# Multi-scale linear attention followed by normalised softmax attention on four images

A Trainium2 kernel in raw Bass, and a series of changes to it. Each change is traced through the code, then its result is given.

The kernel handles four images in turn, and while the second half of one image is worked on, the convolution and the first products of the next are already issued. The sync queue loads images and residuals and stores results; the scalar engine splits each image into a rounded part `hi`, and `split_lo` forms the remainder `lo`, so that the tensor engine can form products from the two parts. The tensor engine fills PSUM through two rotating sets of banks, four for `a_slot` and two for `d_slot`. Each slot has a fixed number in `A_AT` or `D_AT`, and the semaphores `a_full`, `a_free`, `d_full` and `d_free` count slots filled and drained. The depthwise convolution is shared between the vector engine, for the first image also the tensor engine, and a pair in which the scalar engine writes products into the ring `prod` and the pool adds them up, ordered by `prod_ready` and `conv_pool`.

## The inputs

The reference program's inputs, by name, type and shape:

~~~text
x: float32 [4, 256, 32, 32]
L0_conv_wq: float32 [256, 256]
L0_conv_wk: float32 [256, 256]
L0_conv_wv: float32 [256, 256]
L0_conv_dw_kernel: float32 [768, 1, 5, 5]
L0_conv_pw_kernel: float32 [768, 8, 1, 1]
L0_conv_proj_kernel: float32 [256, 512, 1, 1]
L0_conv_bn_gamma: float32 [256]
L0_conv_bn_beta: float32 [256]
L0_conv_bn_mean: float32 [256]
L0_conv_bn_var: float32 [256]
L1_conv_f_w: float32 [256, 256]
L1_conv_f_b: float32 [256]
L1_conv_g_w: float32 [256, 256]
L1_conv_g_b: float32 [256]
L1_conv_h_w: float32 [256, 256]
L1_conv_h_b: float32 [256]
L1_conv_o_w: float32 [256, 256]
L1_conv_o_b: float32 [256]
~~~

## The kernel

This version passes the check below. Parts that the changes do not touch are left out, as marked.

~~~python
from contextlib import ExitStack
import numpy as np
import concourse.bass as bass
from concourse import mybir
ALU = mybir.AluOpType
ACT = mybir.ActivationFunctionType
AX = mybir.AxisListType
F32 = mybir.dt.float32
F32R = mybir.dt.float32r
P = 128
B = 4
C = 256
SIDE = 32
N = SIDE * SIDE
CK = C // P
HALF = N // 2
NB = N // P
D = 8
HEADS = C // D
HPT = P // D
TILES = 3 * CK
TAPS = 5
PAD = TAPS // 2
ROW = SIDE + PAD
IMG = (SIDE + 2 * PAD) * ROW + PAD
IMG += -IMG % 4
KV0 = PAD * ROW
RB = -(-SIDE * ROW // P)
SCW = P + 1
ROW_BUFS = 3
PT_BUFS = 2
ATT_EPS = 1e-15
BN_EPS = 1e-5
NORM_EPS = 1e-5
NTAPS = TAPS * TAPS
MIDDLE = NTAPS // 2
TAP_ORDER = [MIDDLE] + [i for i in range(NTAPS) if i not in (MIDDLE, MIDDLE + 1)] + [MIDDLE + 1]
DVE_TILES = (2, 3, 0, 1)
POOL_TILES = (4, 5)
SHARED_TILE = 1
LATE = 10
SHARED_TAPS = 7
PROD_BUFS = 3
KV_TILES = (2, 4, 5, 3)
Q_TILES = (0, 1)
PE_TILE, PE_SHARED_TILE = 5, 0
PE_SHARED_TAPS = 10
PE_TAPS = [(PE_TILE, i) for i in range(NTAPS)] + [(PE_SHARED_TILE, i) for i in range(PE_SHARED_TAPS)]
PE_SHARED_END = (PE_SHARED_TILE, PE_SHARED_TAPS)
SHARED_AT = 32
CARRY = 18
def pool_order(taps):
    own = [(t, i) for i in range(NTAPS) for t in POOL_TILES]
    for i in range(SHARED_TAPS):
        own.insert(SHARED_AT + 2 * i, (SHARED_TILE, LATE + i))
    return [tap for tap in own if tap in taps]
LATE_SEQ = [(SHARED_TILE, i) for i in range(LATE)]
ALL_TAPS = [(t, i) for t in range(TILES) for i in range(NTAPS)]
POOL_SEQ = pool_order(ALL_TAPS)
FIRST_POOL_SEQ = pool_order([tap for tap in ALL_TAPS if tap not in PE_TAPS])
DVE_SEQ = [(t, i) for t in DVE_TILES for i in range(NTAPS) if (t, i) not in POOL_SEQ + LATE_SEQ]
DVE_TAPS, PRODUCTS = len(DVE_SEQ), len(POOL_SEQ)
KV_TAPS = sum(t not in Q_TILES for t, _ in DVE_SEQ)
assert DVE_SEQ.index(PE_SHARED_END) < DVE_TAPS - CARRY
POOL_STARTS = [(t, 0) for t in POOL_TILES] + [(SHARED_TILE, LATE)]
ADD_SEQ = [tap for tap in POOL_SEQ if tap not in POOL_STARTS]
FIRST_ADD_SEQ = [tap for tap in FIRST_POOL_SEQ if tap not in POOL_STARTS]
POOL_ADDS = len(ADD_SEQ)
TAPS_SCORES_PW, TAPS_DEN_PW, TAPS_SCORES_RAW, TAPS_DEN_RAW = 10, 4, 1, 0
TAPS_Q_PW = (2, 3)
TAPS_PROJ = (0, 1, 0, 0, 0, 0, 1, 2)
TAPS_HT = (0, 2, 0, 2)
TAPS_FOLD = (1, 0)
TAPS_T = (0, 2, 0, 1)
TAPS_Q_RAW = (0, 1)
TAPS_MAX = (2, 2, 2, 2, 2, 2, 0, 1, 0, 0)
TAPS_ATT = (0, 0, 4, 4, 2, 2, 3, 5, 2, 1)
LATES_PWKV = (2, 1, 0, 1, 0, 1, 0, 0)
LATES_RAWKV = (3, 0, 0, 1, 6, 4, 5, 1)
PRODUCTS_RAWKV = (0, 0, 0, 1, 0, 1, 0, 0)
PRODUCTS_PWQ = 2
PRODUCTS_RAWQ = (0, 0, 1, 1)
PRODUCTS_KVT = (0, 0, 1, 0, 0, 1, 1, 1, 2)
PRODUCTS_MB = 3
PRODUCTS_X1 = (2, 1, 2, 0)
PRODUCTS_X1T = (0, 2, 1, 0)
PRODUCTS_FOLD = 1
PRODUCTS_T = (1, 2, 0, 3)
PRODUCTS_EXP = (2, 3, 4, 1, 1, 2, 1, 0, 0, 1)
PRODUCTS_ATT = (1, 2, 2, 1, 1, 4, 3, 5, 0, 3)
RSTD_AT = (15, 15)
FIRST_TAPS = 65
FIRST_WEIGHTS = 24
FIRST_PRODUCTS_RAWKV = (0, 0, 0, 1, 2, 0, 0, 2)
FIRST_PRODUCTS_KVT = (0, 1, 0, 0, 0, 0, 0, 0, 0)
FIRST_PRODUCTS_RAWQ = (0, 0, 0, 2)
FIRST_PRODUCTS_CONV = (10, 7, 6)
FIRST_PRODUCTS_M = 18
A_BANKS = 4
D_BANKS = 2
A_RAWKV, A_RAWQ, A_KVT, A_PWQ, A_PWKV, A_X1T = 2 * len(KV_TILES), 2 * len(Q_TILES), RB, 2 * CK, NB, NB // 2
A_CONV = 2
D_BC, D_PROJ, D_T, D_HT = 2 * CK, 2 * CK, 2 * CK, NB // 2
UNITS = [(0, 0), (1, 0), (0, 1), (1, 1)]
QUARTERS = 4
QUARTER = N // QUARTERS
KD_STEP = HEADS + HPT
E_PAIR, T_PAIR = 0, 2
STORES = 4
def conv_seq_kernel(nc, x, wqkv, dw, pw, proj, bn, fgw, hw, ow, l1b, masks, out):
    with ExitStack() as ctx:
        def sb(name, shape, dt=F32):
            return ctx.enter_context(nc.sbuf_tensor(name, shape, dt))
        def sem(name):
            return ctx.enter_context(nc.semaphore(name))
        x_in = sb("x_in", [P, CK, N])
        hi = sb("hi", [P, CK, N], F32R)
        lo = sb("lo", [P, CK, N], F32R)
        t_hi = sb("t_hi", [P, CK, N], F32R)
        t_lo = sb("t_lo", [P, CK, N], F32R)
        raw = sb("raw", [P, TILES, IMG])
        conv = sb("conv", [P, TILES, N])
        rows = sb("rows", [P, ROW_BUFS, N])
        q_raw = sb("q_raw", [P, 2, CK, N])
        prod = sb("prod", [P, PROD_BUFS, N])
        pt = sb("pt", [P, PT_BUFS, NB, P])
        kt = sb("kt", [P, RB, C])
        vt = sb("vt", [P, RB, CK, SCW + 1])
        x1 = sb("x1", [P, CK, N])
        x1_t = sb("x1_t", [P, NB, C])
        ht = sb("ht", [P, NB, C])
        wqkv_hi = sb("wqkv_hi", [P, CK, TILES * P], F32R)
        wqkv_lo = sb("wqkv_lo", [P, CK, TILES * P], F32R)
        fg = sb("fg", [P, CK, C])
        fold_hi = sb("fold_hi", [P, CK, C], F32R)
        fold_lo = sb("fold_lo", [P, CK, C], F32R)
        pw_sb = sb("pw_sb", [P, TILES, P])
        proj_sb = sb("proj_sb", [P, 2 * CK, C])
        dw_sb = sb("dw_sb", [P, TILES, NTAPS])
        oh_w = sb("oh_w", [P, CK, C])
        mask_sb = sb("mask_sb", [P, 2 * P + HPT + CK * P])
        bn_sb = sb("bn_sb", [P, 4, CK])
        l1b_sb = sb("l1b_sb", [P, 4, CK])
        small = sb("small", [P, 16, 8])
        oh_b = sb("oh_b", [P, C])
        s_masked = sb("s_masked", [P, CK, P])
        s_t = sb("s_t", [P, CK, P])
        kd = sb("kd", [P, CK * KD_STEP])
        mb = sb("mb", [P, 2 * CK, C])
        den = sb("den", [P, QUARTER])
        stats = sb("stats", [P, CK, 2, 6])
        mv = sb("mv", [P, CK, 2])
        row_c = sb("row_c", [P, NB])
        late = rows[:, CK, :]
        qp = rows[:, 0:CK, :]
        ident = mask_sb[:, 0:P]
        mask_blk = mask_sb[:, P:2 * P]
        mask_head = mask_sb[:, 2 * P:2 * P + HPT]
        head_rows = mask_sb[:, 2 * P + HPT:].rearrange("p (h m) -> p h m", h=CK)
        raw_img = raw[:, :, 0:(SIDE + 2 * PAD) * ROW].rearrange("p t (y x) -> p t y x", x=ROW)
        wqkv_st = conv[:, 0:2, :].rearrange("p a n -> p (a n)")[:, 0:CK * TILES * P].rearrange(
            "p (k m) -> p k m", k=CK)
        fg_st = conv[:, 2, :].rearrange("p (w k m) -> p w k m", w=2, k=CK)
        hw_st = conv[:, 3, 0:CK * C].rearrange("p (k m) -> p k m", k=CK)
        ow_st = conv[:, 3, CK * C:].rearrange("p (k m) -> p k m", k=CK)
        gamma, beta, mean, var = (bn_sb[:, i, :] for i in range(4))
        f_b, g_b, h_b, o_b = (l1b_sb[:, i, :] for i in range(4))
        bn_ve, bn_scale, bn_shift, minus_half = (small[:, i, 0:CK] for i in range(4))
        neg_max, row_sum, row_rcp = (small[:, i, :] for i in (5, 6, 7))
        u_b, row_v, row_c0 = small[:, 11, 0:CK], small[:, 11, CK:2 * CK], small[:, 11, 2 * CK:2 * CK + 1]
        rstd_mean, rstd_v, rstd_mean_v, t_b = (small[:, i, 0:CK] for i in range(12, 16))
        ones = small[:, 4, 0:1]
        stat_ve, stat_rstd = (small[:, i, 0:CK] for i in (8, 9))
        bn_tmp = small[:, 10, 0:CK]
        ps = ctx.enter_context(nc.psum_tensor("ps", [P, 8, 512], F32))
        acc = ps[:, 6:8, :].rearrange("p a n -> p (a n)").rearrange("p (y x) -> p y x", x=SIDE)
        qkv_loaded = sem("qkv_loaded")
        conv_loaded = sem("conv_loaded")
        w_loaded = sem("w_loaded")
        x_loaded = sem("x_loaded")
        res_loaded = sem("res_loaded")
        stored = sem("stored")
        weights_hi = sem("weights_hi")
        weights_lo = sem("weights_lo")
        constants_set = sem("constants_set")
        images_cleared = sem("images_cleared")
        bn_ve_ready = sem("bn_ve_ready")
        bn_rstd_ready = sem("bn_rstd_ready")
        bn_ready = sem("bn_ready")
        diagonals_ready = sem("diagonals_ready")
        oh_full = sem("oh_full")
        oh_w_ready = sem("oh_w_ready")
        fg_full = sem("fg_full")
        fg_ready = sem("fg_ready")
        vec_full = sem("vec_full")
        vec_ready = sem("vec_ready")
        hi_ready = sem("hi_ready")
        lo_ready = sem("lo_ready")
        a_full = sem("a_full")
        a_free = sem("a_free")
        d_full = sem("d_full")
        d_free = sem("d_free")
        den_ready = sem("den_ready")
# ... lines 204 to 224 left out
        CONV_LOADS, W_LOADS = 16 * 3, 16 * 6
        A_AT, D_AT = {}, {}
        def lay_out(table, units, b, at):
            for name, n in units:
                table[name, b] = at
                at += n
            return at
# ... lines 232 to 234 left out
        A_FIRST, D_FIRST = a_end, d_end
        for b_ in range(B):
# ... lines 237 to 245 left out
            d_end = lay_out(D_AT, [("sc_raw", nx)], b_ + 1, d_end)
            d_end = lay_out(D_AT, [("proj", D_PROJ), ("ht", D_HT), ("fold", 1), ("row", 1), ("t", D_T)], b_, d_end)
            d_end = lay_out(D_AT, [("den_raw", nx), ("bc_raw", D_BC * nx)], b_ + 1, d_end)
            d_end = lay_out(D_AT, [("v", NB)], b_, d_end)
        def dve_count(b, n):
            return DVE_TAPS * b + n
        def product_count(b, n):
            return len(FIRST_POOL_SEQ) + (PRODUCTS + LATE) * b - PRODUCTS + n
        def add_count(b, n):
            return len(FIRST_ADD_SEQ) + (POOL_ADDS + LATE - 1) * b - POOL_ADDS + n
        def late_product_count(b, n):
            return product_count(b, PRODUCTS) + n
        def late_add_count(b, n):
            return add_count(b, POOL_ADDS) + n
        def a_bank(slot):
            return ps[:, slot % A_BANKS, :]
        def d_bank(slot):
            return ps[:, 4 + slot % D_BANKS, :]
        def split_lo(engine, b):
            for h in range(2):
                engine.wait_ge(hi_ready, 2 * b + h + 1)
                cols = slice(h * HALF, (h + 1) * HALF)
                engine.tensor_tensor(lo[:, :, cols], x_in[:, :, cols], hi[:, :, cols].bitcast(F32),
                                     ALU.subtract).then_inc(lo_ready, 1)
        def shift(i):
            return TAP_ORDER[i] // TAPS - PAD, TAP_ORDER[i] % TAPS - PAD
        def weight(t, i):
            return dw_sb[:, t, TAP_ORDER[i]:TAP_ORDER[i] + 1]
        def tap_view(t, i):
            dy, dx = shift(i)
            o = (PAD + dy) * ROW + PAD + dx
            return raw[:, t, o:o + SIDE * ROW].rearrange("p (y x) -> p y x", x=ROW)[:, :, 0:SIDE]
        def image_drained(b, t):
            return (A_AT["raw_q", b] + 2 * (Q_TILES.index(t) + 1) if t in Q_TILES
                    else A_AT["raw_kv", b] + 2 * (KV_TILES.index(t) + 1))
        def conv_read(b, t):
            return A_AT["pwq", b] + A_PWQ if t in Q_TILES else A_AT["pwkv", b] + A_PWKV
        def inner(image, i):
            dy, dx = shift(i)
            return image[:, max(0, -dy):SIDE - max(0, dy), max(0, -dx):SIDE - max(0, dx)]
        def square(image):
            return image.rearrange("p (y x) -> p y x", x=SIDE)
        def diagonal(t, i):
            n = PE_TAPS.index((t, i))
            for buffer in (conv[:, PE_SHARED_TILE, :], ht[:, 0:4, :].rearrange("p a c -> p (a c)"),
                           ht[:, 4:8, :].rearrange("p a c -> p (a c)"), x1[:, 0, :], x1[:, 1, :]):
                if n < N // P:
                    return buffer[:, n * P:(n + 1) * P]
                n -= N // P
        block = ctx.enter_context(nc.Block())
        @block.sync
        def _(sp):
            def load_x(b):
                sp.dma_start(x_in[:], x[b]).then_inc(x_loaded, 16)
            def load_residual(b):
                sp.dma_start(x1[:], x[b]).then_inc(res_loaded, 16)
            sp.dma_start(wqkv_st, wqkv).then_inc(qkv_loaded, 16)
            load_x(0)
            sp.dma_start(mask_sb[:], masks).then_inc(conv_loaded, 16)
            sp.dma_start(dw_sb[:], dw).then_inc(conv_loaded, 16)
            sp.dma_start(bn_sb[:], bn).then_inc(conv_loaded, 16)
            sp.dma_start(l1b_sb[:], l1b).then_inc(w_loaded, 16)
            sp.dma_start(fg_st, fgw).then_inc(w_loaded, 16)
            sp.dma_start(hw_st, hw).then_inc(w_loaded, 16)
            sp.dma_start(ow_st, ow).then_inc(w_loaded, 16)
            sp.dma_start(pw_sb[:], pw).then_inc(w_loaded, 16)
            sp.dma_start(proj_sb[:], proj).then_inc(w_loaded, 16)
            sp.wait_ge(lo_ready, 2)
            load_x(1)
            sp.wait_ge(a_free, A_FIRST)
            load_residual(0)
            for b in range(B):
                if b + 2 < B:
                    sp.wait_ge(lo_ready, 2 * (b + 2))
                    load_x(b + 2)
                if b + 1 < B:
                    sp.wait_ge(d_full, D_AT["row", b] + 1)
                    load_residual(b + 1)
                for q in range(STORES):
                    blocks = slice(q * NB // STORES, (q + 1) * NB // STORES)
                    sp.wait_ge(d_free, D_AT["v", b] + (q + 1) * NB // STORES)
                    sp.dma_start(out[b][:, blocks, :], x1_t[:, blocks, :]).then_inc(stored, 16)
            sp.wait_ge(stored, 16 * STORES * B)
        @block.tensor
        def _(pe):
            def a_slot(slot):
                if slot >= A_BANKS:
                    pe.wait_ge(a_free, slot - A_BANKS + 1)
                return a_bank(slot)
            def d_slot(slot):
                if slot >= D_BANKS:
                    pe.wait_ge(d_free, slot - D_BANKS + 1)
                return d_bank(slot)
            def split_product(dst, terms, before_lo=lambda: None):
                for k, (lh, ll, rh, rl) in enumerate(terms):
                    pe.matmul(dst, lh, rh, start=(k == 0), stop=False)
                    pe.matmul(dst, ll, rh, start=False, stop=False)
                before_lo()
                for k, (lh, ll, rh, rl) in enumerate(terms):
                    mm = pe.matmul(dst, lh, rl, start=False, stop=(k == len(terms) - 1))
                return mm
            def raw_qkv(b, slot, tiles):
                for u in range(2 * len(tiles)):
                    t, h = tiles[u // 2], u % 2
                    if u < 2:
                        pe.wait_ge(lo_ready, 2 * b + h + 1)
                    cols = slice(h * HALF, (h + 1) * HALF)
                    split_product(a_slot(slot + u), [
                        (wqkv_hi[:, k, t * P:(t + 1) * P], wqkv_lo[:, k, t * P:(t + 1) * P],
                         hi[:, k, cols], lo[:, k, cols]) for k in range(CK)]).then_inc(a_full, 1)
            def kv_transposes(b):
                pe.wait_ge(a_free, A_AT["raw_kv", b] + A_RAWKV)
                for j in range(A_KVT):
                    dst = a_slot(A_AT["kvt", b] + j)
                    for t in range(CK, TILES):
                        c0 = (t - CK) * P
                        mm = pe.transpose(dst[:, c0:c0 + P], raw[:, t, KV0 + j * P:KV0 + (j + 1) * P], ident)
                    mm.then_inc(a_full, 1)
# ... lines 364 to 379 left out
            def scores(slot, kv_done, blocks):
                pe.wait_ge(a_free, kv_done)
                dst = d_slot(slot)
                for h in range(CK):
                    for j in range(blocks):
                        mm = pe.matmul(dst[:, h * C:h * C + SCW], kt[:, j, h * P:(h + 1) * P],
                                       vt[:, j, h, 0:SCW], start=(j == 0), stop=(j == blocks - 1))
                mm.then_inc(d_full, 1)
            def score_transposes(slot, scores_slot):
                pe.wait_ge(d_free, scores_slot + 1)
                dst = a_slot(slot)
                for h in range(CK):
                    mm = pe.transpose(dst[:, h * P:(h + 1) * P], s_masked[:, h, :], ident)
                mm.then_inc(a_full, 1)
            def denominators(slot, scores_slot, q, q_done):
                pe.wait_ge(d_free, scores_slot + 1)
                pe.wait_ge(a_free, q_done)
                dst = d_slot(slot)
                for h in range(CK):
                    for g in range(QUARTERS):
                        mm = pe.matmul(dst[HEADS * g:HEADS * (g + 1), 0:QUARTER], kd[:, HEADS * h:HEADS * (h + 1)],
                                       q[:, h, g * QUARTER:(g + 1) * QUARTER], start=(h == 0), stop=(h == CK - 1))
                mm.then_inc(d_full, 1)
            def fused_weights(slot, st_slot, kind):
                pe.wait_ge(a_free, st_slot + 1)
                dst = a_slot(slot)
                for h in range(CK):
                    mm = pe.matmul(dst[:, h * C:(h + 1) * C], s_t[:, h, :], proj_sb[:, CK * kind + h, :],
                                   start=True, stop=True)
                mm.then_inc(a_full, 1)
            def spread_denominators(slot, dens, h):
                pe.wait_ge(den_ready, dens)
                banks = [d_slot(slot + 2 * h + i) for i in range(2)]
                for i in range(2):
# ... lines 414 to 420 left out
                    if i == 0:
                        mm.then_inc(bc_part, 1)
                mm.then_inc(d_full, 2)
            def energy(b, i):
                if i > 0:
                    pe.wait_ge(exp_done, NB * b + i)
                q = slice(i * P, (i + 1) * P)
                steps = [(t_hi[:, k, q], m[:, k]) for k in range(CK) for m in (hi, lo)]
                steps += [(t_lo[:, k, q], hi[:, k]) for k in range(CK)]
                for s, (lhs, m) in enumerate(steps):
                    for h in range(2):
                        mm = pe.matmul(ps[:, E_PAIR + h, :], lhs, m[:, h * HALF:(h + 1) * HALF],
                                       start=(s == 0), stop=(s == len(steps) - 1))
                mm.then_inc(e_full, 1)
            def p_transposes(b, i):
                pe.wait_ge(exp_done, NB * b + i + 1)
                for u in range(2):
                    if i > 0:
                        pe.wait_ge(t_free, 16 * b + 2 * (i - 1) + u + 1)
                    for j in range(4):
                        key = (4 * u + j) * P
                        mm = pe.transpose(ps[:, T_PAIR + u, j * P:(j + 1) * P], rows[:, i % ROW_BUFS, key:key + P],
                                          ident)
                    mm.then_inc(t_full, 1)
            def values(b, i):
                pe.wait_ge(t_free, 16 * b + 2 * (i + 1))
                dst = d_slot(D_AT["v", b] + i)
                for j in range(NB):
                    mm = pe.matmul(dst[:, 0:C], pt[:, i % PT_BUFS, j, :], ht[:, j, :],
                                   start=(j == 0), stop=(j == NB - 1))
                mm.then_inc(d_full, 1)
            def output_weights(b, u):
                pe.wait_ge(x1_hi, D_PROJ * b + (CK if u < D_HT // 2 else D_PROJ))
                dst = d_slot(D_AT["ht", b] + u)
                for i in range(2):
                    n = slice((2 * u + i) * P, (2 * u + i + 1) * P)
                    for k in range(CK):
                        mm = pe.matmul(dst[:, i * C:(i + 1) * C], x1[:, k, n], oh_w[:, k, :],
                                       start=(k == 0), stop=(k == CK - 1))
                mm.then_inc(d_full, 1)
            def body(b):
                with_next = b + 1 < B
# ... lines 463 to 499 left out
                for u, (c, h) in enumerate(UNITS):
                    dst = d_slot(D_AT["proj", b] + u)
                    for k in range(2 * CK):
                        q = q_raw[:, b % 2] if k < CK else qp
                        mm = pe.matmul(dst, mb[:, k, c * P:(c + 1) * P], q[:, k % CK, h * HALF:(h + 1) * HALF],
                                       start=(k == 0), stop=(k == 2 * CK - 1))
                    mm.then_inc(d_full, 1)
                if with_next:
                    score_transposes(A_AT["st_raw", b + 1], D_AT["sc_raw", b + 1])
# ... lines 509 to 513 left out
                output_weights(b, 3)
                pe.wait_ge(x1_hi, D_PROJ * (b + 1))
                for u in range(A_X1T):
                    dst = a_slot(A_AT["x1t", b] + u)
# ... lines 518 to 523 left out
                for c in range(CK):
                    pe.wait_ge(rstd_ready, CK * b + c + 1)
                    for k in range(CK):
                        mm = pe.matmul(dst[:, k * C + c * P:k * C + (c + 1) * P],
                                       stat_rstd[:, c:c + 1].to_broadcast([P, P]), ident, start=True, stop=True)
                mm.then_inc(d_full, 1)
                dst = d_slot(D_AT["row", b])
                pe.wait_ge(stat_products, b + 1)
# ... lines 532 to 538 left out
                for i in range(NB):
                    for k in range(CK):
                        mm = pe.matmul(dst[:, i:i + 1], x1[:, k, i * P:(i + 1) * P], rstd_v[:, k:k + 1],
                                       start=(k == 0), stop=(k == CK - 1))
                mm.then_inc(d_full, 1)
                pe.wait_ge(d_free, D_AT["fold", b] + 1)
                for u, (c, h) in enumerate(UNITS):
                    cols, m = slice(h * HALF, (h + 1) * HALF), slice(c * P, (c + 1) * P)
                    split_product(d_slot(D_AT["t", b] + u),
                                  [(fold_hi[:, k, m], fold_lo[:, k, m], hi[:, k, cols], lo[:, k, cols])
                                   for k in range(CK)]).then_inc(d_full, 1)
                if with_next:
                    denominators(D_AT["den_raw", b + 1], D_AT["sc_raw", b + 1], q_raw[:, (b + 1) % 2],
                                 A_AT["raw_q", b + 1] + A_RAWQ)
                pe.wait_ge(a_free, A_AT["x1t", b] + A_X1T)
# ... lines 554 to 585 left out
            for m in range(CK):
                cols = slice(m * P, (m + 1) * P)
                for k in range(CK):
                    pe.matmul(ps[:, 4, cols], h_b[:, k:k + 1].to_broadcast([P, P]), ow_st[:, k, cols],
                              start=(k == 0), stop=False)
                pe.matmul(ps[:, 4, cols], o_b[:, m:m + 1].to_broadcast([P, P]), ident, start=False, stop=True)
            vec = ps[:, 4, C:C + 5]
            for m in range(CK):
                cols = slice(m * P, (m + 1) * P)
                for k in range(CK):
                    mm = pe.matmul(vec[:, m:m + 1], fg_st[:, 1, k, cols], f_b[:, k:k + 1],
                                   start=(k == 0), stop=(k == CK - 1))
                for k in range(CK):
                    mm = pe.matmul(vec[:, CK + m:CK + m + 1], fg_st[:, 0, k, cols], g_b[:, k:k + 1],
                                   start=(k == 0), stop=(k == CK - 1))
            for k in range(CK):
                mm = pe.matmul(vec[:, 2 * CK:2 * CK + 1], f_b[:, k:k + 1].to_broadcast([P, P]), g_b[:, k:k + 1],
                               start=(k == 0), stop=(k == CK - 1))
            mm.then_inc(vec_full, 1)
            kv_transposes(0)
            raw_qkv(0, A_AT["raw_q", 0], Q_TILES)
            pe.wait_ge(a_free, A_AT["raw_q", 0] + A_RAWQ)
            pe.wait_ge(diagonals_ready, 1)
            diagonal_conv(A_AT["conv", 0], PE_TILE, NTAPS)
            diagonal_conv(A_AT["conv_shared", 0], PE_SHARED_TILE, PE_SHARED_TAPS)
            pe.wait_ge(vec_ready, 1)
            scores(D_AT["sc_raw", 0], A_AT["kvt", 0] + A_KVT, RB)
            score_transposes(A_AT["st_raw", 0], D_AT["sc_raw", 0])
            denominators(D_AT["den_raw", 0], D_AT["sc_raw", 0], q_raw[:, 0], A_AT["raw_q", 0] + A_RAWQ)
            fused_weights(A_AT["mb_raw", 0], A_AT["st_raw", 0], 0)
            for h in range(CK):
                spread_denominators(D_AT["bc_raw", 0], 1, h)
            for b in range(B):
                body(b)
        @block.scalar
        def _(act):
            def split_x(b):
                act.wait_ge(x_loaded, 16 * (b + 1))
                for h in range(2):
                    cols = slice(h * HALF, (h + 1) * HALF)
                    act.activation(hi[:, :, cols], x_in[:, :, cols], ACT.Copy).then_inc(hi_ready, 1)
            def raw_qkv(b, slot, tiles, products):
                for u in range(2 * len(tiles)):
                    t, h = tiles[u // 2], u % 2
                    act.wait_ge(a_full, slot + u + 1)
                    src = a_bank(slot + u)
                    if t < CK:
                        act.activation(q_raw[:, b % 2, t, h * HALF:(h + 1) * HALF], src, ACT.Relu)
                    y0 = PAD + h * SIDE // 2
                    act.copy(raw_img[:, t, y0:y0 + SIDE // 2, PAD:PAD + SIDE],
                             src.rearrange("p (y x) -> p y x", x=SIDE)).then_inc(a_free, 1)
                    products(u)
            def conv_products(b, first, last):
                seq, adds = (POOL_SEQ, ADD_SEQ) if b else (FIRST_POOL_SEQ, FIRST_ADD_SEQ)
                for n in range(first, min(last, len(seq))):
                    t, i = seq[n]
                    if (t, i) in POOL_STARTS:
                        act.wait_ge(a_free, image_drained(b, t))
                        if b:
                            act.wait_ge(a_full, conv_read(b - 1, t))
                        dst, part = conv[:, t, :], False
                    else:
                        m = adds.index((t, i))
                        if b:
                            act.wait_ge(conv_pool, add_count(b, max(m - PROD_BUFS + 1, 0)))
                        elif m >= PROD_BUFS:
                            act.wait_ge(conv_pool, m - PROD_BUFS + 1)
                        dst, part = prod[:, m % PROD_BUFS, :], True
                    product(dst, t, i, part)
            def product(dst, t, i, part):
                dst, view = square(dst), tap_view(t, i)
                if part:
                    dst, view = inner(dst, i), inner(view, i)
                act.activation(dst, view, ACT.Copy, scale=weight(t, i)).then_inc(prod_ready, 1)
            def late_products(b, first, last):
                for n in range(first, min(last, LATE)):
                    if n > 0:
                        act.wait_ge(conv_pool, late_add_count(b, max(n - PROD_BUFS, 0)))
                    product(late if n == 0 else prod[:, (n - 1) % PROD_BUFS, :], *LATE_SEQ[n], n > 0)
            def keys_values(slot, units, products):
                for j in range(units):
                    act.wait_ge(a_full, slot + j + 1)
                    src = a_bank(slot + j)
                    act.activation(kt[:, j, :], src[:, 0:C], ACT.Relu)
                    act.copy(vt[:, j, :, 0:P], src[:, C:2 * C].rearrange("p (h d) -> p h d", h=CK)).then_inc(a_free, 1)
                    products(j)
            def score_transposes(slot):
                act.wait_ge(a_full, slot + 1)
                act.copy(s_t[:], a_bank(slot)[:, 0:C].rearrange("p (h m) -> p h m", h=CK)).then_inc(a_free, 1)
            def fused_weights(slot, kind):
                act.wait_ge(a_full, slot + 1)
                act.copy(mb[:, CK * kind:CK * (kind + 1), :],
                         a_bank(slot).rearrange("p (h m) -> p h m", h=CK)).then_inc(a_free, 1)
            def diagonal_conv(slot, t):
                for h in range(A_CONV):
                    act.wait_ge(a_full, slot + h + 1)
                    act.copy(conv[:, t, h * HALF:(h + 1) * HALF], a_bank(slot + h)).then_inc(a_free, 1)
            def body(b):
                with_next = b + 1 < B
                done, late_done = [0], [0]
                def lates(n):
                    late_products(b, late_done[0], late_done[0] + n)
                    late_done[0] += n
                def products(n):
                    if with_next and n:
                        lates(LATE)
                        conv_products(b + 1, done[0], done[0] + n)
                        done[0] += n
                def spread(counts):
                    return lambda u: products(counts[u])
# ... lines 696 to 709 left out
                if with_next:
                    act.wait_ge(conv_dve, dve_count(b, DVE_TAPS))
                    act.wait_ge(conv_pool, late_add_count(b, LATE - 1))
                    raw_qkv(b + 1, A_AT["raw_q", b + 1], Q_TILES, spread(PRODUCTS_RAWQ))
                    act.wait_ge(d_full, D_AT["sc_pw", b] + 1)
                    keys_values(A_AT["kvt", b + 1], A_KVT, spread(PRODUCTS_KVT))
                act.wait_ge(res_loaded, 16 * (b + 1))
# ... lines 717 to 721 left out
                for u, (c, h) in enumerate(UNITS):
                    cols = slice(h * HALF, (h + 1) * HALF)
                    act.wait_ge(x1_ready, D_PROJ * b + u + 1)
                    act.copy(x1[:, c, cols], d_bank(D_AT["proj", b] + u))
                    act.activation(hi[:, c, cols], d_bank(D_AT["proj", b] + u), ACT.Copy).then_inc(x1_hi, 1)
                    products(PRODUCTS_X1[u])
                if with_next:
# ... lines 729 to 739 left out
                act.activation(fold_hi[:], d_bank(D_AT["fold", b]).rearrange("p (k m) -> p k m", k=CK),
                               ACT.Copy).then_inc(fold_hi_ready, 1)
                products(PRODUCTS_FOLD)
                act.wait_ge(d_free, D_AT["row", b] + 1)
                for u, (c, h) in enumerate(UNITS):
                    act.wait_ge(d_full, D_AT["t", b] + u + 1)
                    act.activation(t_hi[:, c, h * HALF:(h + 1) * HALF], d_bank(D_AT["t", b] + u),
                                   ACT.Identity, bias=t_b[:, c:c + 1]).then_inc(t_hi_ready, 1)
                    products(PRODUCTS_T[u])
                def exps(i):
                    act.wait_ge(max_ready, NB * b + i + 1)
                    if i >= ROW_BUFS:
                        act.wait_ge(t_full, 16 * b + 2 * (i - ROW_BUFS) + 2)
                    act.activation(rows[:, i % ROW_BUFS, :],
                                   ps[:, E_PAIR:E_PAIR + 2, :].rearrange("p a n -> p (a n)"), ACT.Exp,
                                   bias=neg_max[:, i:i + 1], accum_out=row_sum[:, i:i + 1]).then_inc(exp_done, 1)
                def transposed(i):
                    if i >= PT_BUFS:
                        act.wait_ge(d_full, D_AT["v", b] + i - PT_BUFS + 1)
                    for u in range(2):
                        act.wait_ge(t_full, 16 * b + 2 * i + u + 1)
                        act.copy(pt[:, i % PT_BUFS, 4 * u:4 * u + 4, :],
                                 ps[:, T_PAIR + u, :].rearrange("p (j q) -> p j q", j=4)).then_inc(t_free, 1)
# ... lines 763 to 772 left out
            act.wait_ge(qkv_loaded, 16)
            act.activation(wqkv_hi[:], wqkv_st, ACT.Copy).then_inc(weights_hi, 1)
            split_x(0)
            done = [0]
            def products(n):
                conv_products(0, done[0], done[0] + n)
                done[0] += n
# ... lines 780 to 802 left out
        def _(dve):
            steps = [0]
            def step(op):
                op.then_inc(dve_step, 1)
                steps[0] += 1
                dve.wait_ge(dve_step, steps[0])
            def tap(dst, t, i, before=acc):
                w = weight(t, i)
                if before is None:
                    return dve.tensor_scalar(dst, tap_view(t, i), w, None, ALU.mult)
                view = tap_view(t, i)
                if dst is before:
                    view, dst, before = (inner(a, i) for a in (view, dst, before))
                return dve.scalar_tensor_tensor(dst, view, w, before, ALU.mult, ALU.add)
# ... lines 817 to 842 left out
            def scores(slot):
                dve.wait_ge(d_full, slot + 1)
                src = d_bank(slot).rearrange("p (h c) -> p h c", h=CK)
                dve.tensor_tensor(s_masked[:], src[:, :, 0:P], mask_blk.unsqueeze(1).to_broadcast([P, CK, P]), ALU.mult)
                heads = kd.rearrange("p (h g) -> p h g", g=KD_STEP)[:, :, 0:HPT]
                dve.tensor_tensor(heads, mask_head.unsqueeze(1).to_broadcast([P, CK, HPT]),
                                  src[:, :, P:P + 1].to_broadcast([P, CK, HPT]), ALU.mult).then_inc(d_free, 1)
            def denominators(slot):
                dve.wait_ge(d_full, slot + 1)
                dve.tensor_scalar(den[:], d_bank(slot)[:, 0:QUARTER], ATT_EPS, None, ALU.add).then_inc(d_free, 1)
                dve.wait_ge(d_free, slot + 1)
                dve.reciprocal(den[:], den[:]).then_inc(den_ready, 1)
            def scaled_queries(slot, q, t):
                for h in range(2):
                    u = 2 * t + h
                    cols = slice(h * HALF, (h + 1) * HALF)
                    dve.wait_ge(d_full, slot + u + 1)
                    dve.tensor_tensor(q[:, t, cols], q[:, t, cols], d_bank(slot + u), ALU.mult).then_inc(d_free, 1)
            def body(b):
                with_next = b + 1 < B
                done = [0]
                def taps(n):
                    if with_next:
                        last = min(done[0] + n, DVE_TAPS - CARRY)
                        conv_taps(b + 1, done[0], last)
                        done[0] = last
# ... lines 869 to 880 left out
                for u, (c, h) in enumerate(UNITS):
                    cols = slice(h * HALF, (h + 1) * HALF)
                    bank = d_bank(D_AT["proj", b] + u)
                    dve.wait_ge(d_full, D_AT["proj", b] + u + 1)
                    dve.scalar_tensor_tensor(bank, bank, bn_scale[:, c:c + 1], x1[:, c, cols],
                                             ALU.mult, ALU.add).then_inc(x1_ready, 1)
                    taps(TAPS_PROJ[2 * u])
                    dve.wait_ge(x1_hi, D_PROJ * b + u + 1)
                    op = dve.bn_stats(stats[:, c, h, :], x1[:, c, cols])
                    if h == 1:
# ... lines 891 to 897 left out
                for u in range(D_HT):
                    s = D_AT["ht", b] + u
                    if u == D_HT // 2:
# ... lines 901 to 903 left out
                        dve.tensor_tensor(rstd_mean_v, rstd_mean, row_v, ALU.mult).then_inc(stat_products, 1)
                    dve.wait_ge(d_full, s + 1)
                    dve.tensor_tensor(ht[:, 2 * u:2 * u + 2, :], d_bank(s).rearrange("p (i c) -> p i c", i=2),
                                      oh_b[:].unsqueeze(1).to_broadcast([P, 2, C]), ALU.add).then_inc(d_free, 1)
                    taps(TAPS_HT[u])
                s = D_AT["fold", b]
                folded = d_bank(s).rearrange("p (k m) -> p k m", k=CK)
                dve.wait_ge(d_full, s + 1)
                for k in range(CK):
                    op = dve.scalar_tensor_tensor(folded[:, k, :], fg[:, k, :], stat_rstd[:, k:k + 1], folded[:, k, :],
# ... lines 914 to 918 left out
                s = D_AT["row", b]
                dve.wait_ge(d_full, s + 1)
                bank = d_bank(s)
                step(dve.tensor_tensor(t_b, u_b, bank[:, NB:NB + CK], ALU.subtract))
# ... lines 923 to 936 left out
                for i in range(NB + 2):
# ... lines 938 to 951 left out
                    if i >= 2:
                        s = D_AT["v", b] + i - 2
                        dve.wait_ge(d_full, s + 1)
                        dve.wait_ge(rcp_ready, NB * b + i - 1)
                        dve.scalar_tensor_tensor(x1_t[:, i - 2, :], d_bank(s)[:, 0:C], row_rcp[:, i - 2:i - 1],
# ... lines 957 to 991 left out
        def _(pool):
            def rstd(b, c):
                pool.wait_ge(var_ready, CK * b + c + 1)
                pool.tensor_tensor(stat_rstd[:, c:c + 1], stat_ve[:, c:c + 1], minus_half[:, c:c + 1],
                                   ALU.pow).then_inc(rstd_ready, 1)
            def add(total, m, i):
                total, product = inner(square(total), i), inner(square(prod[:, m % PROD_BUFS, :]), i)
                pool.tensor_tensor(total, total, product, ALU.add).then_inc(conv_pool, 1)
            def conv_adds(b, first, last):
                seq, adds = (POOL_SEQ, ADD_SEQ) if b else (FIRST_POOL_SEQ, FIRST_ADD_SEQ)
                for m in range(first, min(last, len(adds))):
                    t, i = adds[m]
                    n = seq.index((t, i)) + 1
                    pool.wait_ge(prod_ready, product_count(b, n) if b else n)
                    if (t, i - 1) in adds:
                        before = adds.index((t, i - 1)) + 1
                        pool.wait_ge(conv_pool, add_count(b, before) if b else before)
                    add(conv[:, t, :], m, i)
            def late_adds(b):
                for m in range(LATE - 1):
                    pool.wait_ge(prod_ready, late_product_count(b, m + 2))
                    if m > 0:
                        pool.wait_ge(conv_pool, late_add_count(b, m))
                    add(late, m, LATE_SEQ[m + 1][1])
            pool.memset(raw[:], 0.0).then_inc(images_cleared, 1)
            pool.wait_ge(constants_set, 1)
            pool.wait_ge(bn_ve_ready, 1)
            pool.tensor_tensor(bn_tmp, bn_ve, minus_half, ALU.pow).then_inc(bn_rstd_ready, 1)
            conv_adds(0, 0, 4)
            split_lo(pool, 1)
            conv_adds(0, 4, POOL_ADDS)
            for b in range(B):
                late_adds(b)
                if b + 1 < B:
                    conv_adds(b + 1, 0, RSTD_AT[0])
                rstd(b, 0)
                if b + 1 < B:
                    conv_adds(b + 1, RSTD_AT[0], RSTD_AT[1])
                rstd(b, 1)
                if b + 1 < B:
                    conv_adds(b + 1, RSTD_AT[1], POOL_ADDS)
                if b + 2 < B:
                    split_lo(pool, b + 2)
def _partitioned(a, rows):
    return np.ascontiguousarray(np.moveaxis(a.reshape(rows, P, *a.shape[1:]), 0, 1))
def kernel(x, L0_conv_wq, L0_conv_wk, L0_conv_wv, L0_conv_dw_kernel, L0_conv_pw_kernel, L0_conv_proj_kernel,
# ... lines 1038 to 1051 left out
    head_rows = np.tile(np.kron(np.eye(HEADS), np.ones((1, D))), (QUARTERS, 1))
# ... lines 1053 to 1070 left out
    ins = [nc.dram_tensor(n, v.shape, mybir.dt.from_np(v.dtype), kind="ExternalInput").ap() for n, v in arrays.items()]
    out = nc.dram_tensor("out_dram", (B, P, NB, C), F32, kind="ExternalOutput").ap()
# ... lines 1073 to 1078 left out
~~~

## The check

Each version is built for the chip and then run in the instruction-level simulator with its race detector on. The run must end, and the outputs must be finite and agree with the reference within bounds. A version can fail by a data race (a PSUM bank conflict among them), a semaphore race, a deadlock, NaN or inf, wrong values, a read of memory that it has not written, or a refusal by the build. The simulator fills memory that was never written with NaN and refuses most reads of bytes that still belong to an earlier tile.

## Change 1, to the kernel above

~~~diff
--- before.py
+++ after.py
@@ -316,7 +316,7 @@
             load_residual(0)
             for b in range(B):
                 if b + 2 < B:
-                    sp.wait_ge(lo_ready, 2 * (b + 2))
+                    sp.wait_ge(d_full, D_AT["proj", b] + D_PROJ)
                     load_x(b + 2)
                 if b + 1 < B:
                     sp.wait_ge(d_full, D_AT["row", b] + 1)
~~~

The change makes the in-loop `load_x(b + 2)` on the sync queue wait for `d_full` at the end of the `proj` units of batch `b` instead of for `lo_ready`. Two things are to be checked: whether that `d_full` count is reached only after `split_x(b + 1)` and `split_lo` have read `x_in`, and whether the tensor engine can reach it without `x[b + 2]` being loaded.

`split_lo` for batch b + 1 adds to `lo_ready` only after `engine.wait_ge(hi_ready, 2 * b + h + 1)`, so a `lo_ready` of 2(b + 2) covers both readers of `x_in`. In the layout `("sc_raw", nx)` of batch b + 1 stands before `("proj", D_PROJ)` of batch b. The tensor engine adds to `d_full` in slot order, and the Trainium skill's TensorE page says that matmuls complete in program order, so the awaited count includes the scores of b + 1. Those need `kt` and `vt`, hence `kv_transposes`, which waits for `a_free` to pass the `raw_kv` slots of b + 1. `raw_qkv` fills those slots, and its units 0 and 1 wait for `lo_ready` 2(b + 1) + 1 and 2(b + 2). Both readers have finished.

The loop loads only for b = 0 and b = 1. Up to `proj` of batch b the tensor engine needs `x[b]` and `x[b + 1]`; `x[1]` is loaded before the loop and `x[2]` in trip 0. On the scalar engine `split_x(b + 2)` must come after the `proj` loop of batch b, which overwrites `hi`, and the pool reaches `split_lo(pool, b + 2)` last in trip b. The queue's next wait, for `D_AT["row", b] + 1`, lies after `proj` in the same layout, so the new wait closes no circle.

Verdict: it passes the check.

Result: the version passed the check.

## Change 2, on top of change 1

~~~diff
--- before.py
+++ after.py
@@ -40,7 +40,7 @@
 SHARED_TILE = 1
 LATE = 10
 SHARED_TAPS = 7
-PROD_BUFS = 3
+PROD_BUFS = 5
 KV_TILES = (2, 4, 5, 3)
 Q_TILES = (0, 1)
 PE_TILE, PE_SHARED_TILE = 5, 0
@@ -113,7 +113,6 @@
             return ctx.enter_context(nc.sbuf_tensor(name, shape, dt))
         def sem(name):
             return ctx.enter_context(nc.semaphore(name))
-        x_in = sb("x_in", [P, CK, N])
         hi = sb("hi", [P, CK, N], F32R)
         lo = sb("lo", [P, CK, N], F32R)
         t_hi = sb("t_hi", [P, CK, N], F32R)
@@ -177,7 +176,7 @@
         qkv_loaded = sem("qkv_loaded")
         conv_loaded = sem("conv_loaded")
         w_loaded = sem("w_loaded")
-        x_loaded = sem("x_loaded")
+        x_loaded = [sem("x_even_loaded"), sem("x_odd_loaded")]
         res_loaded = sem("res_loaded")
         stored = sem("stored")
         weights_hi = sem("weights_hi")
@@ -265,7 +264,7 @@
             for h in range(2):
                 engine.wait_ge(hi_ready, 2 * b + h + 1)
                 cols = slice(h * HALF, (h + 1) * HALF)
-                engine.tensor_tensor(lo[:, :, cols], x_in[:, :, cols], hi[:, :, cols].bitcast(F32),
+                engine.tensor_tensor(lo[:, :, cols], q_raw[:, b % 2, :, cols], hi[:, :, cols].bitcast(F32),
                                      ALU.subtract).then_inc(lo_ready, 1)
         def shift(i):
             return TAP_ORDER[i] // TAPS - PAD, TAP_ORDER[i] % TAPS - PAD
@@ -296,7 +295,7 @@
         @block.sync
         def _(sp):
             def load_x(b):
-                sp.dma_start(x_in[:], x[b]).then_inc(x_loaded, 16)
+                sp.dma_start(q_raw[:, b % 2], x[b]).then_inc(x_loaded[b % 2], 16)
             def load_residual(b):
                 sp.dma_start(x1[:], x[b]).then_inc(res_loaded, 16)
             sp.dma_start(wqkv_st, wqkv).then_inc(qkv_loaded, 16)
@@ -620,10 +619,10 @@
         @block.scalar
         def _(act):
             def split_x(b):
-                act.wait_ge(x_loaded, 16 * (b + 1))
+                act.wait_ge(x_loaded[b % 2], 16 * (b // 2 + 1))
                 for h in range(2):
                     cols = slice(h * HALF, (h + 1) * HALF)
-                    act.activation(hi[:, :, cols], x_in[:, :, cols], ACT.Copy).then_inc(hi_ready, 1)
+                    act.activation(hi[:, :, cols], q_raw[:, b % 2, :, cols], ACT.Copy).then_inc(hi_ready, 1)
             def raw_qkv(b, slot, tiles, products):
                 for u in range(2 * len(tiles)):
                     t, h = tiles[u // 2], u % 2
~~~

The change removes `x_in`, loads each batch into `q_raw[:, b % 2]` with one load semaphore per parity, and raises `PROD_BUFS` to 5. Two things are to be checked: whether every access to a `q_raw` half by `load_x`, `split_x`, `split_lo`, the `Relu` writes and `proj` is ordered against the next, and whether the `conv_pool` waits protect each `prod` slot at the new depth.

`load_x(0)` and `load_x(1)` are the first writers of the two halves. `split_x(b)` waits in its own parity for 16 (batches 0 and 1) or 32 (batches 2 and 3), and `split_lo` follows through `hi_ready`. On the tensor engine, unit u < 2 of `raw_qkv` waits for `lo_ready` 2b + u + 1 before the product that releases the `Relu` of pixel half u, so both readers of those columns are done. `proj` is the last reader of `q_raw[:, b % 2]`, and `load_x(b + 2)` awaits the `d_full` of its last unit. `d_slot` holds that unit until earlier slots, the scaled queries among them, are freed. Every access is ordered against the next.

Part m goes to `prod[:, m % PROD_BUFS, :]`. The slot was last read by add m - 5, which brings `conv_pool` to m - 4, and the wait is m - 5 + 1. For m < 5 in later batches `add_count(b, 0)` covers all earlier adds. Late product n follows late add n - 6 and awaits n - 5. The two extra slots take 8192 bytes per partition, exactly what `x_in` held.

Verdict: it passes the check.

Result: the version passed the check.

## Change 3, on top of change 2

~~~diff
--- before.py
+++ after.py
@@ -309,7 +309,6 @@
             sp.dma_start(ow_st, ow).then_inc(w_loaded, 16)
             sp.dma_start(pw_sb[:], pw).then_inc(w_loaded, 16)
             sp.dma_start(proj_sb[:], proj).then_inc(w_loaded, 16)
-            sp.wait_ge(lo_ready, 2)
             load_x(1)
             sp.wait_ge(a_free, A_FIRST)
             load_residual(0)
~~~

The change removes the sync queue's wait on `lo_ready` before `load_x(1)`, so that this load is issued directly after the weight loads. Two things are to be checked: whether `q_raw[:, 1]` has no earlier reader or writer that the load must follow, and whether the count that `split_x(0)` awaits in `x_loaded[0]` can come only from the load of `x[0]`.

Batch 0 touches only `q_raw[:, 0]`: `load_x(0)`, `split_x(0)`, `split_lo`, the `Relu`, the scaling and `proj` all index with b % 2 = 0, and the prologue's `denominators` names `q_raw[:, 0]`. The first access to `q_raw[:, 1]` is `load_x(1)` itself, and `split_x(1)` reads it only after `x_loaded[1]` reaches 16. There is nothing for the load to follow.

`load_x(1)` adds its 16 to `x_loaded[1]`. `x_loaded[0]` is raised by `x[0]` and `x[2]`, and `load_x(2)` is issued in trip 0 after `d_full` has passed `proj` of batch 0, long behind `split_x(0)`. A count of 16 in `x_loaded[0]` can come only from `x[0]`.

The removed wait also delayed `split_x(1)`, which overwrites `hi`. Unit 1 of the tensor engine's `raw_qkv` for batch 0 waits for that same `lo_ready` 2 and reads `hi` afterwards. So the wait never guarded those reads, and the order that does guard them already lies behind `split_lo` of batch 0.

Verdict: it passes the check.

Result: the version passed the check.

## Change 4, on top of change 2

~~~diff
--- before.py
+++ after.py
@@ -40,7 +40,7 @@
 SHARED_TILE = 1
 LATE = 10
 SHARED_TAPS = 7
-PROD_BUFS = 5
+PROD_BUFS = 3
 KV_TILES = (2, 4, 5, 3)
 Q_TILES = (0, 1)
 PE_TILE, PE_SHARED_TILE = 5, 0
@@ -309,7 +309,6 @@
             sp.dma_start(ow_st, ow).then_inc(w_loaded, 16)
             sp.dma_start(pw_sb[:], pw).then_inc(w_loaded, 16)
             sp.dma_start(proj_sb[:], proj).then_inc(w_loaded, 16)
-            sp.wait_ge(lo_ready, 2)
             load_x(1)
             sp.wait_ge(a_free, A_FIRST)
             load_residual(0)
~~~

The change sets `PROD_BUFS` back to 3 and issues `load_x(1)` without the preceding wait on `lo_ready`. Two things are to be checked: whether the scalar engine and the pool can both advance past `split_x(1)` and `split_lo(pool, 1)` with three `prod` slots, and whether `load_x(1)` writes only bytes that no unfinished access of batch 0 uses.

With three slots, part m of batch 0 waits for `conv_pool` m - 2. `conv_adds(0, 0, 4)` brings `conv_pool` to 4 before the pool stops in `split_lo(pool, 1)` for `hi_ready` 3, so parts 0 to 6 can be issued. `FIRST_PRODUCTS_RAWKV`, `FIRST_PRODUCTS_KVT` and `FIRST_PRODUCTS_RAWQ` allot 5 + 1 + 2 = 8 products. The first is the start (4, 0); the other seven are parts 0 to 6, and part 6 asks for exactly 4. These counts, and the instruction order of both engines, are those of the kernel at the top. What differs ahead of `split_x(1)` is its load, which now waits for nothing, so `x_loaded[1]` reaches 16 and `hi_ready` 3 and 4 release the pool.

`load_x(1)` writes `q_raw[:, 1]`, while every access of batch 0 has index 0, and those after `load_x(0)` follow `x_loaded[0]`. `hi` keeps its guard too: unit 1 of `raw_qkv` for batch 0 reads `hi` only after `lo_ready` 2, so the removed wait never separated that read from `split_x(1)`.

Verdict: it passes the check.

Result: the version passed the check.

## Change 5, to the kernel above

~~~diff
--- before.py
+++ after.py
@@ -310,7 +310,6 @@
             sp.dma_start(ow_st, ow).then_inc(w_loaded, 16)
             sp.dma_start(pw_sb[:], pw).then_inc(w_loaded, 16)
             sp.dma_start(proj_sb[:], proj).then_inc(w_loaded, 16)
-            sp.wait_ge(lo_ready, 2)
             load_x(1)
             sp.wait_ge(a_free, A_FIRST)
             load_residual(0)
~~~

The change removes the sync queue's wait on `lo_ready` before `load_x(1)`, leaving `x_in` and `x_loaded` as the kernel has them. Two things are to be checked: whether `x_in` is overwritten only after `split_x(0)` and `split_lo` for batch 0 have read it, and whether `x_loaded` reaching 16 means that the whole of `x[0]` has landed.

`load_x(0)` and `load_x(1)` both write the whole of `x_in[:]`. Between them the sync queue issues nine loads into other buffers and, after the diff, no `wait_ge`. `split_x(0)` and `split_lo` wait on `x_loaded` and `hi_ready`, but neither holds the sync queue back. The Trainium skill's DMA page says that data descriptors carry no barrier, so a later copy on the queue may finish its write before an earlier one. The second write of `x_in` is therefore unordered even against the first. That conflict is met first, because `load_x(1)` is issued without any wait on `x_loaded`, while the two readers start only after a count of 16.

Both copies add 16 to the one `x_loaded`, a single increment from each of 16 engines. Eight engines that have finished both copies also make 16 while the other eight still write `x[0]`. `split_x(0)` can then pass too early, and `load_x(1)` can overwrite columns that it and `split_lo` have yet to read. On a chip `hi` and `lo` could mix two images.

Verdict: it fails with a data race.

Result: the version failed with a data race.

~~~text
RaceCondition: Single-core race (core 0)
WRITE(x_in) without proper synchronization with prior op WRITE(x_in) that updates x_loaded to 16, but this WRITE only waited on x_loaded >= 0. Both are SDMA packets (numbered per (queue, engine) ring, over the whole run, in the order their producers registered them): prior is packets on HWDGE queue of SP (qSPDynamicHW) engines 0,1,2,3,4,5,6,7,8,9,10,11,12,13,14,15 (#1 on engine 0); current is packets on HWDGE queue of SP (qSPDynamicHW) engines 0,1,2,3,4,5,6,7,8,9,10,11,12,13,14,15 (#11 on engine 0): same ring (engine 0), but no packet from #1 up to (not including) #11 carries DMB or WB, and a  [cut]
[cut]
~~~
